# A change to a kernel

A Trainium2 kernel in raw Bass. Each change is traced through the code before it is run; then its result is given, and at the end why.

## The inputs

From the reference program:

~~~python
kernel_name = 'mk_flamingo_gated_d1_seqx_r2_c8eeb5'
~~~

The reference program's inputs, by name, type and shape:

~~~text
x: float32 [16, 256, 512]
ctx_1024: float32 [16, 256, 512]
g_xattn: float32 [1]
g_ffn: float32 [1]
L0_xattn_wq_w: float32 [512, 512]
L0_xattn_wq_b: float32 [512]
L0_xattn_wk_w: float32 [512, 512]
L0_xattn_wk_b: float32 [512]
L0_xattn_wv_w: float32 [512, 512]
L0_xattn_wv_b: float32 [512]
L0_xattn_wo_w: float32 [512, 512]
L0_xattn_wo_b: float32 [512]
L0_ffn_Wr: float32 [512, 8]
L0_ffn_W1: float32 [8, 512, 2048]
L0_ffn_b1: float32 [8, 2048]
L0_ffn_W2: float32 [8, 2048, 512]
L0_ffn_b2: float32 [8, 512]
~~~

## The kernel

This version passes the check below. Parts that the changes do not touch are left out, as marked.

~~~python
from contextlib import ExitStack
import concourse.bass as bass
from concourse import mybir
ALU = mybir.AluOpType
ACT = mybir.ActivationFunctionType
AX = mybir.AxisListType.X
F32 = mybir.dt.float32
F32R = mybir.dt.float32r
BF16 = mybir.dt.bfloat16
I32 = mybir.dt.int32
U32 = mybir.dt.uint32
P = 128
BATCH, SEQ, D = 16, 256, 512
HEADS = 16
DH = D // HEADS
HPB = P // DH
KB = D // P
TPB = SEQ // P
N = BATCH * SEQ
EXPERTS = 8
TOPK = max(4, -(-N * 2 // EXPERTS))
DI = 2048
HB = DI // P
SCALE = float(DH) ** -0.5
EPS = 1e-5
MASKED = -1e30
ROW = D + EXPERTS
SLOTS = 512
PASSES = TOPK // SLOTS
STILES = SLOTS // P
CHUNKS = P // EXPERTS
CHUNK = N // CHUNKS
NS = TOPK // P
STACK = (("hi", "hi", "lo"), ("hi", "lo", "hi"))
VW = DH + 1
FILLS = [("CT0", "P", 0), ("Q2", "A", 0), ("CT1", "P", 1), ("Q3", "A", 1), ("XT0", "P", 2), ("K0", "P", 2),
         ("AT0", "U", 3), ("AT1", "U", 4), ("V0", "P", 4), ("XT1", "P", 5), ("O0", "U", 6), ("O1", "U", 8),
         ("Q0", "P", 10), ("X2T0", "U", 12), ("K1", "P", 12), ("X2T1", "U", 13), ("R", "U", 14), ("V1", "P", 14)]
LONG = ("K0", "K1", "Q0", "V0", "V1", "O0", "O1")
SHORT = ("CT0", "CT1", "XT0", "XT1", "AT0", "AT1")
ORDER = [w for w, _, _ in FILLS]
LAST = BATCH
STEADY = (3, BATCH - 1)
def stages(i):
    if not isinstance(i, int):
        return "PAU"
    return "P" * (i + 1 < BATCH) + "A" * (0 <= i < BATCH) + "U" * (i >= 1)
def fills(i):
    return [(w, s, h) for w, s, h in FILLS if s in stages(i)]
def parts_at(i, n):
    if "A" not in stages(i):
        return [(w, part) for w, _, _ in fills(i) for part in ((0, 1) if w in LONG else (None,))]
    parts = []
    for w, _, at in fills(i):
        parts += [(at, w, 0), (at + 1, w, 1)] if w in LONG else [(at, w, None)]
    return [(w, part) for at, w, part in parts if at == n]
def ends_at(i, n):
    return [w for w, part in parts_at(i, n) if part != 0]
def fill(i, what):
    names = [w for w, _, _ in fills(i)]
    at = names.index(what)
    per = len(FILLS) // 2
    def before(step, bank):
        return sum(sum(n % 2 == bank for n in range(len(fills(s)))) for s in range(-1, step))
    if isinstance(i, int):
        return at % 2, before(i, at % 2) + at // 2 + 1
    return at % 2, i * per + (before(1, at % 2) - per + at // 2 + 1)
def of_row(what, b):
    stage = next(s for w, s, _ in FILLS if w == what)
    return fill({"P": b - 1, "A": b, "U": b + 1}[stage], what)
def block_program(nc, a, out):
    ctx = ExitStack()
    with ctx:
        def sb(name, shape, dt=F32, where=ctx):
            return where.enter_context(nc.sbuf_tensor(name, shape, dt))
        def sem(name):
            return ctx.enter_context(nc.semaphore(name))
        rows_dram = nc.dram_tensor("token_rows", [N, ROW], F32)
# ... lines 79 to 81 left out
        psum = [ctx.enter_context(nc.psum_tensor(f"bank{i}", [P, 512], F32)) for i in range(8)]
# ... lines 83 to 86 left out
        raw2 = [sb(f"w2_raw{p}", [P, D]) for p in range(2)]
        index = sb("index", [P, EXPERTS, TOPK // P], U32)
        b1 = sb("b1", [P, EXPERTS, HB])
        part = sb("part", [P, 2, TPB, P], BF16)
        iota = sb("iota", [P, P], BF16)
        tile_no = sb("tile_no", [P, TPB, BATCH], BF16)
        lane = sb("lane", [P, 1])
        w_in = [sem(f"w_in{p}") for p in range(2)]
        numbers = (part, iota, tile_no, lane)
        selection_phase(nc, a, ident, scores, ring, raw1, raw2, w_in, index, b1, numbers, psum, sem)
        expert_phase(nc, a, out, rows_dram, ident, tanh_g, ring, raw1, raw2, w_in, index, b1, numbers, psum, sb, sem)
def token_numbers(eng, column, token, part, numbers, column_ready, n, ready):
    _, iota, tile_no, lane = numbers
    shape = [P, TPB, BATCH, NS]
    iotas = iota[:, 0:NS].rearrange("p (a b n) -> p a b n", a=1, b=1)
    eng.tensor_tensor(column[:], iotas.to_broadcast(shape), part[:, :, :, None].to_broadcast(shape),
                      ALU.is_equal).then_inc(column_ready, 1)
    eng.wait_ge(column_ready, n)
    eng.sem_inc(ready[1])
    eng.tensor_tensor(token[:, :, :, :, 0], column[:], tile_no[:, :, :, None].to_broadcast(shape), ALU.mult)
    eng.tensor_scalar(token[:, :, :, :, 1], column[:], lane[:, 0:1], None, ALU.mult).then_inc(ready[0], 1)
def attention_phase(nc, a, out, rows_dram, ident, scores, tanh_g, psum, sb_all, sem):
    ctx = ExitStack()
    with ctx:
        def sb(name, shape, dt=F32):
            return sb_all(name, shape, dt, ctx)
# ... lines 113 to 122 left out
        S, PT, O, W = psum[0:2], psum[2:4], psum[4:6], psum[6:8]
# ... lines 124 to 129 left out
        def load_first(sp):
            sp.dma_start(xin[0][:], x_v[0]).then_inc(x_in[0], 16)
            sp.dma_start(cin[0][:], c_v[0]).then_inc(c_in[0], 16)
# ... lines 133 to 136 left out
        xn = sb("xn", [P, TPB, D])
        xnT = [sb(f"xnT_{s}", [P, KB, SEQ], F32R) for s in ("hi", "lo")]
        cT = [sb(f"cT_{s}", [P, KB, SEQ], F32R) for s in ("hi", "lo")]
        aT = [sb(f"aT_{s}", [P, KB, SEQ], F32R) for s in ("hi", "lo")]
        QT = {s: sb(f"QT_{s}", [P, KB, SEQ], F32R) for s in ("hi", "lo")}
        KT = {s: sb(f"KT_{s}", [P, KB, SEQ], F32R) for s in ("hi", "lo")}
        QS = sb("Q_stacked", [len(STACK[0]) * DH, HPB, KB, SEQ], F32R)
        KS = sb("K_stacked", [len(STACK[0]) * DH, HPB, KB, SEQ], F32R)
        V = [sb(f"V{p}", [P, TPB, HEADS, VW]) for p in range(2)]
        E = [sb(f"E{p}", [P, 3 * P]) for p in range(2)]
        ET = [sb(f"ET{p}", [P, 3 * P]) for p in range(2)]
# ... lines 148 to 169 left out
        ones_set = sem("ones_set")
        waited = sem("waited")
        ln1_stats, ln1_mv, ln1_ve, ln1_rstd, xn_ready = map(sem, ("ln1_stats", "ln1_mv", "ln1_ve", "ln1_rstd", "xn_ready"))
        ln2_stats, ln2_mv, ln2_ve, ln2_rstd, xn2_ready = map(sem, ("ln2_stats", "ln2_mv", "ln2_ve", "ln2_rstd", "xn2_ready"))
        filled = [sem(f"filled{n}") for n in range(2)]
        drained = [sem(f"drained{n}") for n in range(2)]
        x_hi, c_hi, a_hi = map(sem, ("x_hi", "c_hi", "a_hi"))
        qk_hi = sem("qk_hi")
        stacked = [sem(f"stacked{n}") for n in range(2)]
        STACKED = 16 * 2 * len(STACK[0]) * HPB
# ... lines 180 to 187 left out
        def wait(eng, semaphore, value):
            if not isinstance(value, int) or value > 0:
                eng.wait_ge(semaphore, value)
        def wait_banks(eng, semaphores, b, whats, banks=(0, 1)):
            for bank in banks:
                of_bank = [w for w in whats if of_row(w, b)[0] == bank]
                if of_bank:
                    eng.wait_ge(semaphores[bank], of_row(max(of_bank, key=ORDER.index), b)[1])
                    if eng is nc.sync:
                        eng.sem_inc(waited)
        def wait_filled(eng, b, *whats):
            wait_banks(eng, filled, b, whats)
        def wait_drained(eng, b, *whats):
            wait_banks(eng, drained, b, whats)
        def exists(b):
            return not isinstance(b, int) or b >= 0
        def at_start(i):
            return isinstance(i, int) and i == -1
        def steps(eng, step, ahead=0):
            for i in range(-1, STEADY[0]):
                step(i, i % 2, i // 2)
            first = STEADY[0]
            turns = (STEADY[1] - ahead - first) // 2
            with eng.Fori(0, turns) as j:
                for k in range(2):
                    step(2 * j + (first + k), (first + k) % 2, j + (first + k) // 2)
            for i in range(first + 2 * turns, LAST + 1):
                step(i, i % 2, i // 2)
        block = ctx.enter_context(nc.Block())
        @block.sync
        def _(sp):
            def stack(half, to, parts, order):
                fbs = slice(half * KB // 2, (half + 1) * KB // 2)
                for n, part_ in enumerate(order):
                    for j in range(HPB):
                        sp.dma_start(to[n * DH:(n + 1) * DH, j, fbs, :].bitcast(F32),
                                     parts[part_][j * DH:(j + 1) * DH, fbs, :].bitcast(F32)).then_inc(stacked[half], 16)
            def step(i, p, h):
                if "A" in stages(i):
                    wait_drained(sp, i, "K1")
                    wait(sp, s_done, i * HEADS)
                    sp.sem_inc(waited)
                    stack(1, KS, KT, STACK[1])
                    wait_drained(sp, i, "Q2", "Q3")
                    stack(1, QS, QT, STACK[0])
                if not isinstance(i, int) or i + 2 < BATCH:
                    wait(sp, xn_ready, TPB * (i + 1))
                    sp.sem_inc(waited)
                    sp.dma_start(xin[p][:], x_v[i + 2]).then_inc(x_in[p], 16)
                    if exists(i):
                        wait_filled(sp, i, "CT1")
                        sp.sem_inc(waited)
                    sp.dma_start(cin[p][:], c_v[i + 2]).then_inc(c_in[p], 16)
                if "A" in stages(i):
                    if exists(i - 2):
                        sp.wait_ge(x1_stored[p], 16 * h)
                        sp.sem_inc(waited)
                    sp.dma_start(x1[p][:], x_v[i]).then_inc(xres_in[p], 16)
                if "P" in stages(i):
                    if "A" in stages(i):
                        sp.wait_ge(s_done, i * HEADS + HEADS // 2)
                        sp.sem_inc(waited)
                    wait_drained(sp, i + 1, "K0")
                    sp.sem_inc(waited)
                    stack(0, KS, KT, STACK[1])
                    wait_drained(sp, i + 1, "Q0")
                    sp.sem_inc(waited)
                    stack(0, QS, QT, STACK[0])
                if "U" in stages(i):
                    q = 1 - p
                    wait_drained(sp, i - 1, "O1")
                    sp.sem_inc(waited)
                    sp.dma_start(out_v[i - 1], x1[q][:]).then_inc(x1_stored[q], 16)
                    sp.wait_ge(prob_ready, i)
                    sp.sem_inc(waited)
                    sp.dma_start(rows_v[i - 1], rows[q][:]).then_inc(rows_stored[q], 16)
            steps(sp, step, 1)
# ... lines 265 to 268 left out
        def _(pool):
            def inverse_deviation(mv, ve, rstd, ready_mv, n_mv, s_ve, n_ve, s_rstd):
                pool.wait_ge(ready_mv, n_mv)
                pool.sem_inc(waited)
                pool.tensor_scalar(ve, mv[:, :, 1], EPS, None, ALU.add).then_inc(s_ve, 1)
                pool.wait_ge(s_ve, n_ve + 1)
                pool.tensor_tensor(rstd, ve, half[:, 0:ve.shape[1]], ALU.pow).then_inc(s_rstd, 1)
                pool.wait_ge(s_rstd, n_ve + 1)
                pool.sem_inc(waited)
            def norm1(b, p):
                inverse_deviation(mv1, ve1[:], rstd1[:], ln1_mv, TPB * (b + 1), ln1_ve, b, ln1_rstd)
                if exists(b - 1):
                    wait_filled(pool, b - 1, "XT1")
                pool.sem_inc(waited)
                for t in range(TPB):
                    pool.tensor_scalar(xn[:, t, :], xin[p][:, t, :], mv1[:, t, 0:1], rstd1[:, t:t + 1],
                                       ALU.subtract, ALU.mult).then_inc(xn_ready, 1)
            def norm2(b, p, h, t):
                inverse_deviation(mv2[:, t:t + 1, :], ve2[:, t:t + 1], rstd2[:, t:t + 1], ln2_mv,
                                  TPB * b + t + 1, ln2_ve, TPB * b + t, ln2_rstd)
                if t == 0 and exists(b - 2):
                    pool.wait_ge(rows_stored[p], 16 * h)
                pool.sem_inc(waited)
                pool.tensor_scalar(rows[p][:, t, 0:D], x1[p][:, t, :], mv2[:, t, 0:1], rstd2[:, t:t + 1],
                                   ALU.subtract, ALU.mult).then_inc(xn2_ready, 1)
            def step(i, p, h):
                q = 1 - p
                hq = h if p else h - 1
                if at_start(i):
                    norm1(0, 0)
                    norm1(1, 1)
                if "U" in stages(i):
                    pool.wait_ge(xres_in[q], 16 * (hq + 1))
                    pool.tensor_tensor(x1[q][:], x1[q][:], bo[:, None, :].to_broadcast([P, TPB, D]),
                                       ALU.add).then_inc(xb_ready, 1)
                if "U" in stages(i):
                    for t in range(TPB):
                        norm2(i - 1, q, hq, t)
                if not isinstance(i, int) or 0 <= i < BATCH - 2:
                    norm1(i + 2, p)
                if "U" in stages(i):
                    pool.wait_ge(prob_ready, i)
                    pool.tensor_copy(scores[:, :, :, bass.ds(i - 1, 1)], prob[:, :, :, None]).then_inc(score_kept, 1)
            steps(pool, step, 1)
        @block.scalar
        def _(act):
            def exp_head(n, e):
                act.wait_ge(least_done, n + 1)
                act.activation(E[e][:, 0:P], E[e][:, 0:P], ACT.Exp, bias=least[e][:, 0:1], scale=-1.0)
                act.activation(E[e][:, P:3 * P], E[e][:, P:3 * P], ACT.Exp, bias=least[e][:, 1:2],
                               scale=-1.0).then_inc(e_done, 1)
            def evacuate(what, i, p):
                bank, n = fill(i, what)
                w = W[bank]
                b, q = i + 1, 1 - p
                two = w[:, :].rearrange("p (k s) -> p k s", k=2)
                if what in ("XT0", "XT1", "CT0", "CT1", "AT0", "AT1"):
                    k = 2 * int(what[-1])
                    to, s_hi = {"X": (xnT, x_hi), "C": (cT, c_hi), "A": (aT, a_hi)}[what[0]]
                    if what == "XT0" and exists(b - 1):
                        wait_filled(act, b - 1, "Q3")
                    if what == "CT0" and exists(b - 1):
                        wait_filled(act, b - 1, "K1", "V1")
                    if what == "AT0" and exists(i - 2):
                        wait_filled(act, i - 2, "O1")
                    act.wait_ge(filled[bank], n)
                    act.activation(to[0][:, k:k + 2, :], two, ACT.Copy).then_inc(s_hi, 1)
                if what in ("Q0", "Q2", "Q3", "K0", "K1"):
                    k = {"Q0": 0, "Q2": 2, "Q3": 3, "K0": 0, "K1": 2}[what]
                    last = k + (1 if what in ("Q0", "K0", "K1") else 0)
                    to, bias = (QT, bq) if what[0] == "Q" else (KT, bk)
                    row = i if what in ("Q2", "Q3") else b
                    wait(act, stacked[k // 2], STACKED * row)
                    act.wait_ge(filled[bank], n)
                    for f in range(k, last + 1):
                        ins = act.activation(to["hi"][:, f, :], two[:, f - k, :], ACT.Identity, bias=bias[:, f:f + 1])
                    ins.then_inc(qk_hi, 1)
                if what in ("X2T0", "X2T1"):
                    t = int(what[-1])
                    if t == 0 and exists(i - 2):
                        wait_filled(act, i - 2, "R")
                    act.wait_ge(filled[bank], n)
                    act.activation(xn2T[:, t, :, :], w[:, :].rearrange("p (k s) -> p k s", k=KB),
                                   ACT.Copy).then_inc(drained[bank], 1)
                if what == "R":
                    bank, n = fill(i, "R")
                    act.wait_ge(drained[bank], n)
                    act.activation(rexp[:], rdiff[:], ACT.Exp).then_inc(r_exp, 1)
            def step(i, p, h):
                for n in range(HEADS if "A" in stages(i) else 1):
                    if "A" in stages(i):
                        g = i * HEADS + n
                        act.wait_ge(t_done, g + 1)
                        wait(act, pv_done, g - 1)
                        act.activation(ET[n % 2][:], PT[n % 2][:, 0:3 * P], ACT.Copy).then_inc(et_done, 1)
                        if n + 1 < HEADS or "P" in stages(i):
                            exp_head(g + 1, (n + 1) % 2)
                    for what in ends_at(i, n):
                        evacuate(what, i, p)
                if at_start(i):
                    exp_head(0, 0)
            steps(act, step)
        @block.vector
        def _(dve):
            def masked_scores(n, e):
                dve.wait_ge(s_done, n + 1)
                wait(dve, t_done, n - 1)
                dve.sem_inc(waited)
                for t, (lo, hi) in enumerate(((0, P), (P, 3 * P))):
                    ins = dve.tensor_tensor_reduce(out=E[e][:, lo:hi], in0=S[e][:, lo:hi], in1=mask[:, lo:hi],
                                                   scale=-SCALE, scalar=-MASKED, op0=ALU.add, op1=ALU.min,
                                                   accum_out=least[e][:, t:t + 1])
                ins.then_inc(least_done, 1)
            def normalise_group(g, p, fb):
                o = O[fb % 2][:, 0:TPB * HPB * VW].rearrange("p (t h v) -> p t h v", t=TPB, v=VW)
                flat = O[fb % 2][:, 0:TPB * HPB * VW].rearrange("p (g v) -> p g v", v=VW)
                dve.wait_ge(pv_done, HPB * (g + 1))
                dve.reciprocal(rsum[:, :], flat[:, :, DH]).then_inc(sums_inv, 1)
                dve.wait_ge(sums_inv, g + 1)
                inv = rsum[:, :].rearrange("p (t h) -> p t h", t=TPB)[:, :, :, None].to_broadcast([P, TPB, HPB, DH])
                dve.tensor_tensor(attn[p][:, :, fb * P:(fb + 1) * P].rearrange("p t (h v) -> p t h v", v=DH),
                                  o[:, :, :, 0:DH], inv, ALU.mult).then_inc(norm_done, 1)
            def ln1(b, p, h):
                dve.wait_ge(x_in[p], 16 * (h + 1))
                wait(dve, ln1_mv, TPB * b)
                for t in range(TPB):
                    dve.bn_stats(stats1[:, t, :], xin[p][:, t, :]).then_inc(ln1_stats, 1)
                dve.wait_ge(ln1_stats, TPB * (b + 1))
                wait(dve, xn_ready, TPB * b)
                dve.sem_inc(waited)
                for t in range(TPB):
                    dve.bn_aggr(mv1[:, t, :], stats1[:, t, :]).then_inc(ln1_mv, 1)
            def evacuate(what, i, p):
                bank, n = fill(i, what.rstrip("+"))
                w = W[bank]
                b, q = i + 1, 1 - p
                two = w[:, :].rearrange("p (k s) -> p k s", k=2)
                if what in ("XT0", "XT1", "CT0", "CT1", "AT0", "AT1"):
                    f = int(what[-1])
                    k = 2 * f
                    to, s_hi = {"X": (xnT, x_hi), "C": (cT, c_hi), "A": (aT, a_hi)}[what[0]]
                    row = i - 1 if what[0] == "A" else b
                    dve.wait_ge(s_hi, 2 * row + f + 1)
                    dve.tensor_tensor(to[1][:, k:k + 2, :], two, to[0][:, k:k + 2, :].bitcast(F32),
                                      ALU.subtract).then_inc(drained[bank], 1)
                if what in ("Q0", "Q2", "Q3", "K0", "K1"):
                    k = {"Q0": 0, "Q2": 2, "Q3": 3, "K0": 0, "K1": 2}[what]
                    last = k + (1 if what in ("Q0", "K0", "K1") else 0)
                    to, bias = (QT, bq) if what[0] == "Q" else (KT, bk)
                    projected = [w_ for w_ in ORDER if w_[0] in "QK"]
                    dve.wait_ge(qk_hi, len(projected) * (i + 1) - 2 + projected.index(what) + 1)
                    dve.sem_inc(waited)
                    for f in range(k, last + 1):
                        ins = dve.scalar_tensor_tensor(out=to["lo"][:, f, :], in0=two[:, f - k, :],
                                                       scalar=bias[:, f:f + 1], in1=to["hi"][:, f, :].bitcast(F32),
                                                       op0=ALU.add, op1=ALU.subtract)
                    ins.then_inc(drained[bank], 1)
                if what in ("V0", "V1"):
                    t = int(what[-1])
                    if t == 0 and exists(b - 2):
                        dve.wait_ge(pv_done, HEADS * (b - 1))
                    dve.wait_ge(filled[bank], n)
                    dve.tensor_tensor(V[q][:, t, :, 0:DH], w[:, :].rearrange("p (h v) -> p h v", v=DH),
                                      bv[:, :].rearrange("p (h v) -> p h v", v=DH), ALU.add).then_inc(drained[bank], 1)
                if what in ("O0", "O1"):
                    t = int(what[-1])
                    dve.wait_ge(filled[bank], n)
                    dve.wait_ge(xb_ready, i)
                    dve.scalar_tensor_tensor(out=x1[q][:, t, :], in0=w[:, :], scalar=tanh_g[:, 0:1],
                                             in1=x1[q][:, t, :], op0=ALU.mult, op1=ALU.add).then_inc(drained[bank], 1)
                if what in ("O0+", "O1+"):
                    t = int(what[1])
                    dve.wait_ge(drained[bank], n)
                    wait(dve, ln2_mv, TPB * (i - 2) + t + 1)
                    dve.bn_stats(stats2[:, t, :], x1[q][:, t, :]).then_inc(ln2_stats, 1)
                    dve.wait_ge(ln2_stats, TPB * (i - 1) + t + 1)
                    wait(dve, xn2_ready, TPB * (i - 2) + t + 1)
                    dve.sem_inc(waited)
                    dve.bn_aggr(mv2[:, t, :], stats2[:, t, :]).then_inc(ln2_mv, 1)
                if what == "R":
                    logits = w[:, 0:TPB * EXPERTS].rearrange("p (t e) -> p t e", t=TPB)
                    dve.wait_ge(filled[bank], n)
                    dve.tensor_reduce(rmax[:], logits, AX, ALU.max).then_inc(r_max, 1)
                    dve.wait_ge(r_max, i)
                    wait(dve, r_exp, i - 1)
                    dve.tensor_tensor(rdiff[:], logits, rmax[:, :, None].to_broadcast([P, TPB, EXPERTS]),
                                      ALU.subtract).then_inc(drained[bank], 1)
            def router_end(i, p):
                q = 1 - p
                dve.wait_ge(r_exp, i)
                dve.tensor_reduce(rtot[:], rexp[:], AX, ALU.add).then_inc(r_tot, 1)
                dve.wait_ge(r_tot, i)
                dve.reciprocal(rinv[:], rtot[:]).then_inc(r_inv, 1)
                dve.wait_ge(r_inv, i)
                inv = rinv[:, :, None].to_broadcast([P, TPB, EXPERTS])
                wait(dve, score_kept, i - 1)
                dve.tensor_tensor(prob[:], rexp[:], inv, ALU.mult)
                dve.tensor_tensor(rows[q][:, :, D:ROW], rexp[:], inv, ALU.mult).then_inc(prob_ready, 1)
            def step(i, p, h):
# ... lines 468 to 470 left out
                if at_start(i):
                    ln1(0, 0, 0)
                for n in range(HEADS if "A" in stages(i) else 1):
                    if "A" in stages(i):
                        g = i * HEADS + n
                        if n + 1 < HEADS or "P" in stages(i):
                            masked_scores(g + 1, (n + 1) % 2)
                        if n % HPB == 1 and n > 1:
                            normalise_group(i * KB + n // HPB - 1, p, n // HPB - 1)
                    if "U" in stages(i) and n == (1 if "A" in stages(i) else 0):
                        normalise_group(i * KB - 1, 1 - p, KB - 1)
                    if "A" in stages(i):
                        for what in ends_at(i, n - 1)[-1:]:
                            if what not in SHORT:
                                evacuate(what, i, p)
                        for what in ends_at(i, n - 2):
                            if what in ("O0", "O1"):
                                evacuate(what + "+", i, p)
                        for what in ends_at(i, n):
                            if what in SHORT or what != ends_at(i, n)[-1]:
                                evacuate(what, i, p)
                    if n == 7 and not (isinstance(i, int) and i + 2 >= BATCH):
                        ln1(i + 2, p, h + 1)
                    if n == HEADS - 1 or "A" not in stages(i):
                        for what in ends_at(i, n):
                            if what == "V1" and "A" in stages(i) and "U" in stages(i):
                                router_end(i, p)
                            if what == ends_at(i, n)[-1] or "A" not in stages(i):
                                evacuate(what, i, p)
                            if what in ("O0", "O1"):
                                evacuate(what + "+", i, p)
                        if "U" in stages(i) and not ("A" in stages(i) and "P" in stages(i)):
                            router_end(i, p)
                if at_start(i):
# ... lines 505 to 508 left out
        def _(pe):
            def scores_of(i, p, n):
                fb, j = divmod(n, HPB)
                g = i * HEADS + n
                if n % (HEADS // 2) == 0:
                    pe.wait_ge(stacked[n // (HEADS // 2)], STACKED * (i + 1))
                wait(pe, least_done, g - 1)
                s = S[n % 2]
                pe.matmul(s[:, 0:P], QS[:, j, fb, 0:P], KS[:, j, fb, 0:P], start=True, stop=True)
                pe.matmul(s[:, P:3 * P], QS[:, j, fb, P:2 * P], KS[:, j, fb, :], start=True,
                          stop=True).then_inc(s_done, 1)
            def turn(i, n):
                g = i * HEADS + n
                pe.wait_ge(e_done, g + 1)
                wait(pe, et_done, g - 1)
                for k in range(3):
                    ins = pe.transpose(PT[n % 2][:, k * P:(k + 1) * P], E[n % 2][:, k * P:(k + 1) * P], ident[:])
                ins.then_inc(t_done, 1)
            def values_of(i, p, n):
                fb, j = divmod(n, HPB)
                g = i * HEADS + n
                if n == 0:
                    wait_drained(pe, i, "V0", "V1")
# ... lines 532 to 535 left out
                    wait(pe, norm_done, i * KB + fb - 1)
                o = O[fb % 2]
                at0, at1 = j * VW, (HPB + j) * VW
                et, v = ET[n % 2], V[p]
                pe.matmul(o[:, at0:at0 + VW], et[:, 0:P], v[:, 0, n, :], start=True, stop=True)
                pe.matmul(o[:, at1:at1 + VW], et[:, P:2 * P], v[:, 0, n, :], start=True, stop=False)
                pe.matmul(o[:, at1:at1 + VW], et[:, 2 * P:3 * P], v[:, 1, n, :], start=False,
                          stop=True).then_inc(pv_done, 1)
            def products(to, pairs, part):
                n = 3 * len(pairs)
                terms = [(x, y) for (lh, ll), (rh, rl) in pairs for x, y in ((lh, rh), (lh, rl), (ll, rh))]
                which = range(n) if part is None else range(part * n // 2, (part + 1) * n // 2)
                for at in which:
                    ins = pe.matmul(to, *terms[at], start=(at == 0), stop=(at == n - 1))
                return ins
            def filling(what, part, i, p):
                bank, n = fill(i, what)
                w = W[bank]
                b, q = i + 1, 1 - p
                if not part:
                    wait(pe, drained[bank], n - 1)
                if what in ("XT0", "XT1", "CT0", "CT1", "AT0", "AT1"):
                    k0 = 2 * int(what[-1])
                    if what[0] == "X":
                        src = xn
                        pe.wait_ge(xn_ready, TPB * (b + 1))
                    elif what[0] == "C":
                        src = cin[q]
                        pe.wait_ge(c_in[q], 16 * (hrow(b, q)))
                    else:
                        src = attn[q]
                        pe.wait_ge(norm_done, KB * i)
                    for k in range(2):
                        for t in range(TPB):
                            ins = pe.transpose(w[:, (k * TPB + t) * P:(k * TPB + t + 1) * P],
                                               src[:, t, (k0 + k) * P:(k0 + k + 1) * P], ident[:])
                if what in ("Q0", "Q2", "Q3", "K0", "K1"):
                    if what == "Q0" and not part:
                        wait_banks(pe, drained, b, ("XT0", "XT1"), (1 - bank,))
                    if what == "K0" and not part:
                        wait_banks(pe, drained, b, ("CT0", "CT1"), (1 - bank,))
                    k = {"Q0": 0, "Q2": 2, "Q3": 3, "K0": 0, "K1": 2}[what]
                    last = k + (1 if what in ("Q0", "K0", "K1") else 0)
                    name, src = ("wq", xnT) if what[0] == "Q" else ("wk", cT)
                    for f in range(k, last + 1) if part is None else (k + part,):
                        cols = slice(f * P, (f + 1) * P)
                        ins = products(w[:, (f - k) * SEQ:(f - k + 1) * SEQ],
                                       [((w_hi[name][:, c, cols], w_lo[name][:, c, cols]),
                                         (src[0][:, c, :], src[1][:, c, :])) for c in range(KB)], None)
                if what in ("V0", "V1", "O0", "O1"):
                    if what == "O0" and not part:
                        wait_banks(pe, drained, i - 1, ("AT0", "AT1"), (1 - bank,))
                    if what == "V0" and not part:
                        wait_banks(pe, drained, b, ("CT0", "CT1"), (1 - bank,))
                    t = int(what[-1])
                    cols = slice(t * P, (t + 1) * P)
                    name, src = ("wv", cT) if what[0] == "V" else ("wo", aT)
                    ins = products(w[:, :], [((src[0][:, c, cols], src[1][:, c, cols]),
                                              (w_hi[name][:, c, :], w_lo[name][:, c, :])) for c in range(KB)], part)
                if what in ("X2T0", "X2T1"):
                    t = int(what[-1])
                    pe.wait_ge(xn2_ready, TPB * (i - 1) + t + 1)
                    for k in range(KB):
                        ins = pe.transpose(w[:, k * P:(k + 1) * P], rows[q][:, t, k * P:(k + 1) * P], ident[:])
                if what == "R":
                    wait_banks(pe, drained, i - 1, ("X2T0", "X2T1"), (1 - bank,))
                    for t in range(TPB):
                        for k in range(KB):
                            ins = pe.matmul(w[:, t * EXPERTS:(t + 1) * EXPERTS], xn2T[:, t, k, :], wr[:, k, :],
                                            start=(k == 0), stop=(k == KB - 1))
                if part != 0:
                    ins.then_inc(filled[bank], 1)
            halves_of = {}
            def hrow(b, q):
                return halves_of["h"] + 1
            def step(i, p, h):
                halves_of["h"] = h if not p else h + 1
                for n in range(HEADS if "A" in stages(i) else 1):
                    if "A" in stages(i):
                        if n + 1 < HEADS:
                            scores_of(i, p, n + 1)
                        turn(i, n)
                    if n > 0:
                        values_of(i, p, n - 1)
                    elif "U" in stages(i):
                        values_of(i - 1, 1 - p, HEADS - 1)
                    if n == HEADS - 1 and "P" in stages(i):
                        scores_of(i + 1, 1 - p, 0)
                    for what, part in parts_at(i, n):
                        filling(what, part, i, p)
                if at_start(i):
                    scores_of(0, 0, 0)
            steps(pe, step)
def weights_setup(nc, a, const_ready, ident, mask, half, bq, bk, bv, bo, wr, tanh_g, w_hi, w_lo, names, W, load_first,
                  sem):
    ctx = ExitStack()
    with ctx:
        raw = {n: ctx.enter_context(nc.sbuf_tensor(n + "_raw", [P, KB, D], F32)) for n in names}
        gates = ctx.enter_context(nc.sbuf_tensor("gates", [P, 2], F32))
        bo_raw = ctx.enter_context(nc.sbuf_tensor("bo_raw", [P, D], F32))
# ... lines 636 to 642 left out
        def _(sp):
            for n in names:
                src = a[f"L0_xattn_{n}_w"].rearrange("(f p) d -> p f d", p=P)
                for f in range(KB):
                    sp.dma_start(raw[n][:, f], src[:, f]).then_inc(w_in[n], 16)
            load_first(sp)
        @block.gpsimd
        def _(pool):
# ... lines 651 to 656 left out
            for c in (0, 2):
                pool.affine_select(out=mask[:, c * P:(c + 1) * P], in_=mask[:, c * P:(c + 1) * P],
                                   compare_op=ALU.is_ge, fill=MASKED, base=0, pattern=[[-1, P]],
                                   channel_multiplier=1).then_inc(const_ready, 1)
            with nc.allow_non_contiguous_dma(reason="512 words of each bias"):
                pool.dma_start(bq[:], a["L0_xattn_wq_b"].rearrange("(f p) -> p f", p=P)).then_inc(small_in, 16)
                pool.dma_start(bk[:], a["L0_xattn_wk_b"].rearrange("(f p) -> p f", p=P)).then_inc(small_in, 16)
# ... lines 664 to 672 left out
        def _(act):
            for n, name in enumerate(names):
                if n == len(names) - 1:
                    act.wait_ge(small_in, 16 * small)
                    act.activation(tanh_g[:], gates[:], ACT.Tanh).then_inc(gate_ready, 1)
                for k in range(KB):
                    f = n * KB + k
                    act.wait_ge(w_turned, f + 1)
                    act.activation(w_hi[name][:, k, :], W[f % len(W)][:, :], ACT.Copy).then_inc(w_hi_done, 1)
        @block.vector
        def _(dve):
            for n, name in enumerate(names):
                for k in range(KB):
                    f = n * KB + k
                    dve.wait_ge(w_hi_done, f + 1)
                    dve.tensor_tensor(w_lo[name][:, k, :], W[f % len(W)][:, :], w_hi[name][:, k, :].bitcast(F32),
                                      ALU.subtract).then_inc(w_lo_done, 1)
        @block.tensor
        def _(pe):
            pe.wait_ge(ident_ready, 1)
            for n, name in enumerate(names):
                pe.wait_ge(w_in[name], 16 * KB)
                for k in range(KB):
                    f = n * KB + k
                    if f >= len(W):
                        pe.wait_ge(w_lo_done, f - len(W) + 1)
                    for c in range(KB):
                        ins = pe.transpose(W[f % len(W)][:, c * P:(c + 1) * P], raw[name][:, c, k * P:(k + 1) * P], ident[:])
                    ins.then_inc(w_turned, 1)
def load_block(sp, a, raw1, raw2, w_in, e, m):
    w1 = a["L0_ffn_W1"].rearrange("e (k p) (m h) -> e m p k h", p=P, h=P)
    w2 = a["L0_ffn_W2"].rearrange("e (m p) d -> e m p d", p=P)
    sp.dma_start(raw1[m % 2][:], w1[e, m]).then_inc(w_in[m % 2], 16)
    sp.dma_start(raw2[m % 2][:], w2[e, m]).then_inc(w_in[m % 2], 16)
def selection_phase(nc, a, ident, scores, ring, raw1, raw2, w_in, index, b1, numbers, psum, sem):
    ctx = ExitStack()
    TOP_BIT = 29
    part, iota, tile_no, lane = numbers
    with ctx:
        def sb(name, shape, dt=F32):
            return ctx.enter_context(nc.sbuf_tensor(name, shape, dt))
        sc = sb("sc", [P, CHUNK])
        same = sb("same_expert", [P, P], BF16)
        before = sb("chunks_before", [P, P], BF16)
# ... lines 717 to 751 left out
        def _(sp):
            with nc.allow_non_contiguous_dma(reason="the experts' first biases, one word to a partition"):
                sp.dma_start(b1[:], a["L0_ffn_b1"].rearrange("e (m p) -> p e m", p=P)).then_inc(b1_in, 16)
            for m in range(HB):
                if m >= 2:
                    sp.wait_ge(w_lo_done, m - 1)
                load_block(sp, a, raw1, raw2, w_in, 0, m)
            sp.wait_ge(b1_in, 16)
        @block.scalar
        def _(act):
            for m in range(HB):
                act.wait_ge(w_in[m % 2], 32 * (m // 2 + 1))
                act.activation(ring["w1_hi"][:, m], raw1[m % 2][:], ACT.Copy)
                act.activation(ring["w2_hi"][:, m], raw2[m % 2][:], ACT.Copy).then_inc(w_hi_done, 1)
# ... lines 766 to 791 left out
        def _(dve):
# ... lines 793 to 817 left out
            def then(ins):
                done[0] += 1
                ins.then_inc(step_done, 1)
                dve.wait_ge(step_done, done[0])
# ... lines 822 to 844 left out
            then(dve.tensor_scalar(part_i[:, 1], flat, P.bit_length() - 1, None, ALU.arith_shift_right))
            dve.tensor_copy(part[:].rearrange("p a t f -> p (a t f)"),
                            part_i[:].rearrange("p a f -> p (a f)")).then_inc(part_ready, 1)
            dve.wait_ge(part_ready, 1)
            dve.wait_ge(consts, 3)
            for t in range(TPB):
                dve.tensor_tensor(slot[:, t], iota[:, None, :].to_broadcast([P, BATCH, P]),
                                  part[:, 0, t, 0:CHUNKS, None].to_broadcast([P, BATCH, P]), ALU.is_equal)
            token_numbers(dve, column, token, part[:, 1, :, 0:CHUNKS], numbers, column_ready, 1, (hot_ready, passed))
            dve.wait_ge(hot_used, 1)
            then(dve.tensor_copy(found[:].rearrange("p s v -> p (s v)"), psum[5][:, 0:NS * 2]))
            dve.scalar_tensor_tensor(out=index[:, 0, :], in0=found[:, :, 0], scalar=float(P), in1=found[:, :, 1],
                                     op0=ALU.mult, op1=ALU.add)
        @block.tensor
# ... lines 859 to 879 left out
def expert_phase(nc, a, out, rows_dram, ident, tanh_g, ring, raw1, raw2, w_in, index, b1, numbers, psum, sb_all, sem):
    ctx = ExitStack()
    part, iota, tile_no, lane = numbers
    PIECES = 8
    TILES = N // P // PIECES
    LAST_E = EXPERTS - 1
    TURN_AT = 9
    with ctx:
        def sb(name, shape, dt=F32):
            return sb_all(name, shape, dt, ctx)
        xg = sb("xg", [P, STILES, ROW])
        xT = [[sb(f"xT{u}_{s}", [P, KB, SLOTS], F32R) for s in ("hi", "lo")] for u in range(2)]
# ... lines 892 to 904 left out
        H, XB, Y = psum[0:2], psum[2:4], psum[4:8]
# ... lines 906 to 927 left out
        def experts(eng, expert):
            with eng.Fori(0, LAST_E) as e:
                expert(e, False)
            expert(LAST_E, True)
        @block.sync
        def _(sp):
            sp.dma_start(b2[:], a["L0_ffn_b2"][0].partition_broadcast(P)).then_inc(b2_in, 16)
            def expert(e, last):
                if last:
                    return
# ... lines 938 to 949 left out
        def _(pool):
            pool.sem_inc(y_clear)
            def gather(e, u, half_):
                tiles = slice(half_ * STILES, (half_ + 1) * STILES)
                pool.tensor_copy(picks[half_][:, None, :], index[:, bass.ds(e, 1), tiles]).then_inc(picked, 1)
                pool.wait_ge(picked, u + 1)
                pool.wait_ge(x_turned, KB * u)
                pool.wait_ge(gate_ready, u)
                pool.sem_inc(passed)
                for t in range(STILES):
                    pool.indirect_dma_start(
                        out=xg[:, t, :], out_offset=None, in_=rows_dram[:, :],
                        in_offset=bass.IndirectOffsetOnAxis(ap=picks[half_][:, t:t + 1], axis=0)).then_inc(xg_in, 16)
            pool.tensor_copy(picks[0][:, None, :], index[:, 0:1, 0:STILES]).then_inc(picked, 1)
            pool.wait_ge(picked, 1)
            for t in range(STILES):
                pool.indirect_dma_start(
                    out=xg[:, t, :], out_offset=None, in_=rows_dram[:, :],
                    in_offset=bass.IndirectOffsetOnAxis(ap=picks[0][:, t:t + 1], axis=0)).then_inc(xg_in, 16)
            def expert(e, last):
                for half_ in range(PASSES):
                    u = PASSES * e + half_
# ... lines 972 to 997 left out
        def _(act):
            act.sem_inc(h_full, 2)
            act.sem_inc(y_free[1], STILES // 2)
            def x_high(f, u2, k):
                act.wait_ge(x_turned, f + 1)
                act.activation(xT[u2][0][:, k, :], XB[k % 2][:, :], ACT.Copy).then_inc(x_hi, 1)
            def w_high(e, m, s):
                act.wait_ge(w_in[m % 2], 32 * (HB // 2) * (e + 1) + 32 * (m // 2 + 1))
                act.wait_ge(y_step, s + 3)
                act.activation(ring["w1_hi"][:, m], raw1[m % 2][:], ACT.Copy)
                act.activation(ring["w2_hi"][:, m], raw2[m % 2][:], ACT.Copy).then_inc(w_hi_done, 1)
            def hidden(e, s, m):
                act.wait_ge(h_filled, s + 1)
                act.wait_ge(h_ready, s + 1)
                act.sem_inc(passed)
                act.activation(h[m % 2][:], H[m % 2][:, :], ACT.Gelu, bias=b1[:, bass.ds(e, 1), m]).then_inc(h_full, 1)
                act.wait_ge(h_full, s + 3)
                act.wait_ge(y_step, s + 1)
                act.activation(h_hi[m % 2][:], h[m % 2][:], ACT.Copy).then_inc(h_hi_done, 1)
            for k in range(KB):
                x_high(k, 0, k)
            hidden(0, 0, 0)
            def expert(e, last):
                for half_ in range(PASSES):
                    u = PASSES * e + half_
# ... lines 1023 to 1041 left out
        def _(dve):
# ... lines 1043 to 1045 left out
            def gates_of(e, u, u2):
                dve.wait_ge(xg_in, 16 * STILES * (u + 1))
                if not isinstance(u, int) or u >= 2:
                    dve.wait_ge(y_clear, u)
                dve.tensor_scalar(gate[u2][:, :, None], xg[:, :, bass.ds(e + D, 1)], tanh_g[:, 1:2], None,
                                  ALU.mult).then_inc(gate_ready, 1)
            def x_low(f, u2, k):
                dve.wait_ge(x_hi, f + 1)
                dve.tensor_tensor(xT[u2][1][:, k, :], XB[k % 2][:, :], xT[u2][0][:, k, :].bitcast(F32),
                                  ALU.subtract).then_inc(x_ready, 1)
            def w_low(e, m):
                dve.wait_ge(w_hi_done, HB * e + m + 1)
                dve.tensor_tensor(ring["w1_lo"][:, m], raw1[m % 2][:], ring["w1_hi"][:, m].bitcast(F32), ALU.subtract)
                dve.tensor_tensor(ring["w2_lo"][:, m], raw2[m % 2][:], ring["w2_hi"][:, m].bitcast(F32),
                                  ALU.subtract).then_inc(w_ready, 1)
            def hidden(s, m):
                dve.wait_ge(h_hi_done, s + 1)
                dve.tensor_tensor(h_lo[m % 2][:], h[m % 2][:], h_hi[m % 2][:].bitcast(F32),
                                  ALU.subtract).then_inc(h_ready, 1)
            def find_tokens(e, n):
                if n == 0:
                    dve.tensor_copy(part_now[:], part[:, :, :, bass.ds((e + 1) * CHUNKS, CHUNKS)]).then_inc(part_cut, 1)
                    dve.wait_ge(part_cut, e + 1)
                    dve.sem_inc(passed)
# ... lines 1070 to 1077 left out
            def found_tokens(e):
                dve.wait_ge(slot_used, PIECES * (e + 1) + 2)
                dve.sem_inc(passed)
                dve.tensor_copy(found[:].rearrange("p s v -> p (s v)"), XB[0][:, 0:NS * 2]).then_inc(found_out, 1)
                dve.wait_ge(found_out, e + 1)
                dve.sem_inc(passed)
                dve.scalar_tensor_tensor(out=index[:, bass.ds(e + 1, 1), :], in0=found[:, None, :, 0], scalar=float(P),
                                         in1=found[:, None, :, 1], op0=ALU.mult, op1=ALU.add).then_inc(index_set, 1)
# ... lines 1086 to 1088 left out
            hidden(0, 0)
            def expert(e, last):
                for half_ in range(PASSES):
                    u = PASSES * e + half_
# ... lines 1093 to 1117 left out
        def _(pe):
            pe.sem_inc(y_step, 2)
            pe.sem_inc(slot_used, 2)
            def turn_tokens(f, u, k):
                if k == 0:
                    pe.wait_ge(xg_in, 16 * STILES * (u + 1))
                if not isinstance(f, int) or f >= 2:
                    pe.wait_ge(x_ready, f - 1)
                for t in range(STILES):
                    ins = pe.transpose(XB[k % 2][:, t * P:(t + 1) * P], xg[:, t, k * P:(k + 1) * P], ident[:])
                ins.then_inc(x_turned, 1)
# ... lines 1129 to 1143 left out
            def second_layer(u, s, m):
                pe.wait_ge(h_ready, s + 3)
                w_hi_, w_lo_ = ring["w2_hi"][:, m, :], ring["w2_lo"][:, m, :]
                for t in range(STILES):
                    if m == 0:
                        pe.wait_ge(y_free[t % 2], STILES // 2 * u + t // 2 + 1)
                    cols = slice(t * P, (t + 1) * P)
                    hi, lo = h_hi[m % 2][:, cols], h_lo[m % 2][:, cols]
                    for n, (x, w) in enumerate(((hi, w_hi_), (hi, w_lo_), (lo, w_hi_))):
                        ins = pe.matmul(Y[t][:, :], x, w, start=(m == 0 and n == 0), stop=(m == HB - 1 and n == 2))
                ins.then_inc(y_step, 1)
            def place_tokens(e, n):
                if n == 0:
                    pe.wait_ge(token_set, e + 1)
                pe.wait_ge(slot_set, PIECES * e + n + 1)
                for c in range(TILES):
                    tok = token[:].rearrange("p t b s v -> p (t b) (s v)")[:, n * TILES + c]
                    ins = pe.matmul(XB[0][:, 0:NS * 2], slot[n % 2][:, c, :], tok, start=(n == 0 and c == 0),
                                    stop=(n == PIECES - 1 and c == TILES - 1))
                ins.then_inc(slot_used, 1)
            for k in range(KB):
                turn_tokens(k, 0, k)
            first_layer(0, 0, 0, 0)
            def expert(e, last):
                for half_ in range(PASSES):
                    u = PASSES * e + half_
# ... lines 1170 to 1185 left out
_OUT = (BATCH, SEQ, D)
def kernel(**inputs):
    import numpy as np
    from concourse import bacc
    from concourse.bass_utils import run_bass_kernel_spmd
    nc = bacc.Bacc("TRN2", target_bir_lowering=False, num_devices=1)
    arrays = {f"in_{n}": np.ascontiguousarray(v) for n, v in inputs.items()}
    args = {n: nc.dram_tensor(f"in_{n}", arrays[f"in_{n}"].shape, mybir.dt.from_np(arrays[f"in_{n}"].dtype),
                              kind="ExternalInput").ap() for n in inputs}
    out = nc.dram_tensor("out_x", _OUT, F32, kind="ExternalOutput").ap()
    block_program(nc, args, out)
    r = run_bass_kernel_spmd(nc, [arrays], core_ids=[0])
    return r.results[0]["out_x"]
~~~

## The check

Each version is built for the chip and then run in the instruction-level simulator with its race detector on. The run must end, and the outputs must be finite and agree with the reference within bounds. A version can fail by a data race, a semaphore race, a deadlock, NaN or inf, wrong values, a read of memory that it has not written, or a refusal by the build. The simulator fills memory that was never written with NaN and refuses most reads of bytes that still belong to an earlier tile.

## Change 1, to the kernel above

~~~diff
--- before.py
+++ after.py
@@ -37,7 +37,8 @@
          ("AT0", "U", 3), ("AT1", "U", 4), ("V0", "P", 4), ("XT1", "P", 5), ("O0", "U", 6), ("O1", "U", 8),
          ("Q0", "P", 10), ("X2T0", "U", 12), ("K1", "P", 12), ("X2T1", "U", 13), ("R", "U", 14), ("V1", "P", 14)]
 LONG = ("K0", "K1", "Q0", "V0", "V1", "O0", "O1")
-SHORT = ("CT0", "CT1", "XT0", "XT1", "AT0", "AT1")
+SHORT = ("CT0", "CT1", "XT0", "XT1", "AT0", "AT1", "Q2", "Q3")
+BLOCKS = {"Q2": (2,), "Q3": (3,), "K0": (0, 1), "Q0": (0, 1), "K1": (2, 3)}
 ORDER = [w for w, _, _ in FILLS]
 LAST = BATCH
 STEADY = (3, BATCH - 1)
@@ -333,16 +334,15 @@
                         wait_filled(act, i - 2, "O1")
                     act.wait_ge(filled[bank], n)
                     act.activation(to[0][:, k:k + 2, :], two, ACT.Copy).then_inc(s_hi, 1)
-                if what in ("Q0", "Q2", "Q3", "K0", "K1"):
-                    k = {"Q0": 0, "Q2": 2, "Q3": 3, "K0": 0, "K1": 2}[what]
-                    last = k + (1 if what in ("Q0", "K0", "K1") else 0)
+                if what in BLOCKS:
+                    k = BLOCKS[what][0]
                     to, bias = (QT, bq) if what[0] == "Q" else (KT, bk)
                     row = i if what in ("Q2", "Q3") else b
                     wait(act, stacked[k // 2], STACKED * row)
                     act.wait_ge(filled[bank], n)
-                    for f in range(k, last + 1):
-                        ins = act.activation(to["hi"][:, f, :], two[:, f - k, :], ACT.Identity, bias=bias[:, f:f + 1])
-                    ins.then_inc(qk_hi, 1)
+                    for f in BLOCKS[what]:
+                        act.activation(to["hi"][:, f, :], two[:, f - k, :], ACT.Identity,
+                                       bias=bias[:, f:f + 1]).then_inc(qk_hi, 1)
                 if what in ("X2T0", "X2T1"):
                     t = int(what[-1])
                     if t == 0 and exists(i - 2):
@@ -364,7 +364,10 @@
                         if n + 1 < HEADS or "P" in stages(i):
                             exp_head(g + 1, (n + 1) % 2)
                     for what in ends_at(i, n):
-                        evacuate(what, i, p)
+                        if what != "R" or "A" not in stages(i):
+                            evacuate(what, i, p)
+                    if n == HEADS - 1 and "U" in stages(i):
+                        evacuate("R", i, p)
                 if at_start(i):
                     exp_head(0, 0)
             steps(act, step)
@@ -411,14 +414,13 @@
                     dve.wait_ge(s_hi, 2 * row + f + 1)
                     dve.tensor_tensor(to[1][:, k:k + 2, :], two, to[0][:, k:k + 2, :].bitcast(F32),
                                       ALU.subtract).then_inc(drained[bank], 1)
-                if what in ("Q0", "Q2", "Q3", "K0", "K1"):
-                    k = {"Q0": 0, "Q2": 2, "Q3": 3, "K0": 0, "K1": 2}[what]
-                    last = k + (1 if what in ("Q0", "K0", "K1") else 0)
+                if what in BLOCKS:
+                    k = BLOCKS[what][0]
                     to, bias = (QT, bq) if what[0] == "Q" else (KT, bk)
-                    projected = [w_ for w_ in ORDER if w_[0] in "QK"]
-                    dve.wait_ge(qk_hi, len(projected) * (i + 1) - 2 + projected.index(what) + 1)
-                    dve.sem_inc(waited)
-                    for f in range(k, last + 1):
+                    projected = [(w_, f) for w_ in BLOCKS for f in BLOCKS[w_]]
+                    for f in BLOCKS[what]:
+                        dve.wait_ge(qk_hi, len(projected) * (i + 1) - 2 + projected.index((what, f)) + 1)
+                        dve.sem_inc(waited)
                         ins = dve.scalar_tensor_tensor(out=to["lo"][:, f, :], in0=two[:, f - k, :],
                                                        scalar=bias[:, f:f + 1], in1=to["hi"][:, f, :].bitcast(F32),
                                                        op0=ALU.add, op1=ALU.subtract)
@@ -569,15 +571,14 @@
                         for t in range(TPB):
                             ins = pe.transpose(w[:, (k * TPB + t) * P:(k * TPB + t + 1) * P],
                                                src[:, t, (k0 + k) * P:(k0 + k + 1) * P], ident[:])
-                if what in ("Q0", "Q2", "Q3", "K0", "K1"):
+                if what in BLOCKS:
                     if what == "Q0" and not part:
                         wait_banks(pe, drained, b, ("XT0", "XT1"), (1 - bank,))
                     if what == "K0" and not part:
                         wait_banks(pe, drained, b, ("CT0", "CT1"), (1 - bank,))
-                    k = {"Q0": 0, "Q2": 2, "Q3": 3, "K0": 0, "K1": 2}[what]
-                    last = k + (1 if what in ("Q0", "K0", "K1") else 0)
+                    k = BLOCKS[what][0]
                     name, src = ("wq", xnT) if what[0] == "Q" else ("wk", cT)
-                    for f in range(k, last + 1) if part is None else (k + part,):
+                    for f in BLOCKS[what] if part is None else (k + part,):
                         cols = slice(f * P, (f + 1) * P)
                         ins = products(w[:, (f - k) * SEQ:(f - k + 1) * SEQ],
                                        [((w_hi[name][:, c, cols], w_lo[name][:, c, cols]),
~~~

### Trace

**Step 1. The hunks.**
- H1: `SHORT` gains "Q2", "Q3", which changes when DVE evacuates them. `BLOCKS` is a new table.
- H2: ACT increments `qk_hi` per block instead of per fill. It reads `W[bank]` and writes `QT/KT["hi"]`.
- H3: ACT moves `evacuate("R")` to `n == HEADS - 1`. This touches `drained`, `r_exp`, `rdiff`, `rexp`.
- H4: DVE waits on `qk_hi` per block. It reads `W[bank]` and `to["hi"]`, and writes `to["lo"]`.
- H5: PE takes `k` and `f` from `BLOCKS`.

**Step 2. H5.** The old ranges were Q0 0..1, Q2 2, Q3 3, K0 0..1, K1 2..3. `BLOCKS` holds the same ranges, so the matmuls are unchanged.

**Step 3. H2 and H4, counts.** In a full step `ends_at` gives:
- n0: CT0, Q2
- n1: CT1, Q3
- n2: XT0
- n3: K0, AT0
- n11: Q0
- n13: K1, X2T1
- n14: R
- n15: V1

ACT's order is Q2, Q3, K0(0,1), Q0(0,1), K1(2,3). This equals `projected`, of length 8.

Step -1 has stage "P" only: K0, Q0, K1 give 6 increments. The formula at i=-1 is `8*0 - 2 + index + 1`. (K0,0) has index 2 and waits for 1, (K0,1) waits for 2, and (K1,3) has index 7 and waits for 6.

At step 0, Q2 waits for 8-2+0+1 = 7 and (K1,3) for 14 = 6+8. At step 15 ("AU"), Q2 waits for 128-2+1 = 127. The count before it is 6+15·8 = 126, so 127 and 128 are the increments of Q2 and Q3. Every value names the intended increment, all from one engine.

**Step 4. H2 and H4, the bank.** `two` is the whole of `w = W[bank]`, one `[P, 512]` fp32 tensor, which is 2 KiB per partition and one bank. Block 0 is columns 0..255 and block 1 is columns 256..511, on all 128 partitions.

Before the change, `ins.then_inc(qk_hi, 1)` sat on the last activation, so DVE entered the bank after ACT had finished with it.

Now take K0 at step -1. `fills(-1)` begins CT0, CT1, XT0, K0, so `at` = 3 and the bank is `W[1]`. ACT issues f=0 and then f=1 directly behind it, with no wait between them. DVE runs `dve.wait_ge(qk_hi, 1)`, met when ACT's f=0 completes, and then reads `in0=two[:, 0, :]`. ACT's f=1 reads `two[:, 1, :]` at that time.

Does any other wait hold DVE's f=0 behind ACT's f=1? DVE's preceding instruction is XT0's evacuation, waiting on `x_hi`, which ACT raised before K0. `dve.sem_inc(waited)` waits on nothing. ACT's f=1 waits on nothing from DVE. The two reads are unordered, and they start on the same event.

The Trainium skill, "PSUM — Partial Sum Buffer", states that two engines on one bank and quadrant collide. This includes a ScalarE read against a VectorE read, and disjoint columns, with wrong data for the readers. So this is a PSUM bank conflict. It recurs for K0, Q0 and K1 in every step with "P". Whether the detector reports a read against a read is not stated there; the check does count bank conflicts.

Q2 and Q3 have one block each, so they are still ordered.

**Step 5. H4, SBUF data.** DVE's f reads `to["hi"][:, f, :]` after the increment of that same f. Its write of `to["lo"][:, f]` follows ACT's `wait(act, stacked[k // 2], STACKED * row)` through `qk_hi`. `drained[bank]` rides on DVE's last f, which waited for ACT's last f, so PE's refill and the `stack` DMAs remain behind both engines.

**Step 6. H1, DVE evacuations.** There are three branches.
- At n=0 the third loop tests `what in SHORT or what != ends_at(i, n)[-1]`. It evacuates CT0 and now also Q2.
- At n=1 the first loop sees `ends_at(i, 0)[-1:]` = Q2, now in `SHORT`, and skips it. The third loop evacuates CT1 and Q3.
- At n=2 Q3 is skipped.

At step 15, n0 ends [Q2] and n1 ends [Q3], each evacuated once. Banks at n0 are CT0 in 0 and Q2 in 1; at n1, CT1 in 0 and Q3 in 1. Per-bank `drained` order is unchanged.

Can the earlier wait block? DVE at n=0 runs `masked_scores(g+1)` first and then waits for ACT's Q2. ACT reaches Q2 after `exp_head(g+1)`, which needs `least_done` from that same `masked_scores`, already issued. It also needs `filled[1]` from PE's n=0 fill, which waits on `drained` of the previous step, and `stacked[1]` of the previous row. At n=1, `normalise_group(i*KB-1)` precedes Q3 and needs `values_of(i-1, 15)` from PE's n=0. None of these needs a DVE instruction that comes after the wait, so no cycle forms.

**Step 7. H3, how often R runs.**
- Steps -1 and 0 have no "U", so there is no R.
- Steps 1..15 skip R at n=14 and run it at n=15.
- Step 16 ("U" only) has n=0 only. `"A" not in stages(i)` runs R in the loop, and `n == HEADS - 1` is false.

That is one `r_exp` increment per step from 1 to 16, matching `dve.wait_ge(r_exp, i)`.

**Step 8. H3, ordering.** ACT at n=15 needs `t_done` g+1, then `exp_head(g+1)`, needing `least_done`. DVE at n=15 issues `masked_scores` first, which needs `scores_of(i+1, 0)` from PE's n=15. That call waits on `stacked[0]`, which SP issues after K0 and Q0 drain, by n=12. It precedes V1's second part and needs nothing from `router_end`.

DVE then evacuates R as `ends_at(i, 14)[-1]`, raising `drained[bank]`. ACT's `act.wait_ge(drained[bank], n)` passes and the Exp runs. `router_end` then passes `dve.wait_ge(r_exp, i)`, and V1 follows.

For the overwrite hazards, DVE rewrites `rdiff` only after `wait(dve, r_exp, i - 1)`. ACT rewrites `rexp` only after DVE's R evacuation of step i, and many waited DVE instructions separate that from `router_end(i-1)`.

At step 15 there is no `exp_head` at n=15, and `router_end` runs at the end of the step, after R's evacuation. The move is sound.

**Step 9. Unseen lines.** Parts of DVE's `step` and of `values_of` are left out; the verdict does not rest on them. No buffer is added. Each added `then_inc` sits on its own activation, and each added wait and `sem_inc` pair repeats an existing form.

**Step 10. Forecast.** Counts, branch coverage and waits close in steps 2, 3 and 5 to 8, with no deadlock found. Step 4 stays open. DVE's read of `two[:, 0, :]` is unordered against ACT's read of `two[:, 1, :]` in the same bank and quadrants. It is first met at K0 of step -1 in `W[1]` and repeated in each two-block fill. The expected failure is a PSUM bank conflict reported as a data race. A pass is possible only if reads against reads go unreported.

Verdict before the run: it fails with a data race (chance of passing: 22 in 100).

### Result

The version failed with a data race.

~~~text
PsumBankConflict: PSUM bank conflict (core 0): DVE READ(bank7) and the earlier Activation READ(bank7) both use PSUM bank 7, partitions 0-31, and nothing orders them: the earlier instruction is Activation instruction #22 and engine DVE is only synchronized with Activation instructions through #21.
Prior Instruction I-1320 : ACT Activation out=[dt.float32r@KT_hi_set+256:[[1024, 128], [1, 256]]] in=[dt.float32@bank7_set+256:[[512, 128], [1, 256]], dt.float32@bk_set+1:[[4, 128], [1, 1]], 1, 0] func=ActivationFunctionType.Identity  update:S[qk_hi]++1
Current Instruction I-2298 : DVE TensorScalarPtr out=[dt.float32r@KT_lo_set:[[1024, 128], [1, 256]]] in=[dt.float32@bank7_set:[[512, 128], [1, 256]], dt.float32@bk_set:[[4, 128], [1, 1]], dt.float32@KT_hi_set:[[1024, 128], [1, 256]]] op0=AluOpType.add reverse0=False op1=AluOpType.subtract reverse1=False apply_transpose=False is_tensor_scalar_addr=False is_scalar_tensor_tensor=True is_tensor_tensor_scan=False negate_second_output=False 
  Fil
~~~

## Trying a fix

Step 4 found this: Activation #22 is ACT's K0 block 1, reading `bank7+256`, that is `W[1]`. DVE's block 0 reads `bank7` after `qk_hi` 1, hence synchronized only through #21. DVE must await the fill's last block before its first read; this covers K0, Q0 and K1.

~~~diff
--- before.py
+++ after.py
@@ -419,7 +419,8 @@
                     to, bias = (QT, bq) if what[0] == "Q" else (KT, bk)
                     projected = [(w_, f) for w_ in BLOCKS for f in BLOCKS[w_]]
+                    final = projected.index((what, BLOCKS[what][-1]))
+                    dve.wait_ge(qk_hi, len(projected) * (i + 1) - 2 + final + 1)
+                    dve.sem_inc(waited)
                     for f in BLOCKS[what]:
-                        dve.wait_ge(qk_hi, len(projected) * (i + 1) - 2 + projected.index((what, f)) + 1)
-                        dve.sem_inc(waited)
                         ins = dve.scalar_tensor_tensor(out=to["lo"][:, f, :], in0=two[:, f - k, :],
                                                        scalar=bias[:, f:f + 1], in1=to["hi"][:, f, :].bitcast(F32),
~~~

K0 of step -1 now waits for 2, Q0 for 4 and K1 for 6, so ACT has left the bank before DVE enters. Q2 and Q3 keep their counts, and all increments come from ACT in order. ACT's blocks wait on nothing DVE does later, so no deadlock arises. The remaining risk is a fault the early stop hid in the moved R or the earlier Q2 and Q3 evacuations; their waits appear to close. Chance of passing: 88 in 100.

The patched version passed the check.

The pass confirms that waiting for each fill's last block orders ACT's reads before DVE's in K0, Q0 and K1; it was not run on a chip. This cures the fault. ACT still increments `qk_hi` per block, but DVE gives up starting on block 0 while ACT evacuates block 1, so that finer count no longer admits DVE early.

## Why change 1 failed

The rule is in the Trainium skill, "PSUM — Partial Sum Buffer": two engines on one bank and quadrant collide, read against read and on disjoint columns included. The check applies it to two such accesses that nothing orders.

Before the change, `ins.then_inc(qk_hi, 1)` on the fill's last activation protected the same reads. A chip could be harmed: by that page, reads that overlap in time raise `PSUM_COLLISION` and mostly return wrong data (not run).

The trace in hindsight. Step 4 decided it. The list in step 3 is not the whole of `ends_at`: it leaves out n4, n5, n7, n9 and n12, none of which ends a Q or K fill, so its counts stand. The result settles the doubt of steps 4 and 10: the detector reports a read against a read in one bank. The patched version keeps the `SHORT` change and the moved "R" evacuation, and its pass agrees with the conclusions of steps 6 to 8 in the simulator. It also keeps the per-block increments, and still waits for the 6, 7, 14 and 127 of step 3; the first-block waits of K0, Q0 and K1 are gone, so their counts were not run to the end. Steps 6 and 8 traced around left-out lines of DVE's `step` and `values_of`, as step 9 noted. The passing run showed no second fault.

To carry over. When a semaphore increment is made finer so that a second engine starts on part of a PSUM tile earlier, check whether the first engine still has a read or write in that bank and quadrant that nothing orders against the second engine's. Disjoint columns and read-only access do not make the overlap safe.
